# A change to a kernel

A Trainium2 kernel in raw Bass. Each change is traced through the code before it is run; then its result is given, and at the end why.

## The inputs

The reference program's inputs, by name, type and shape:

~~~text
x: float32 [8, 256, 512]
ctx_2048: float32 [8, 256, 512]
L0_attn_Wq: float32 [16, 512, 32]
L0_attn_bq: float32 [16, 32]
L0_attn_Wk: float32 [16, 512, 32]
L0_attn_bk: float32 [16, 32]
L0_attn_Wv: float32 [16, 512, 32]
L0_attn_bv: float32 [16, 32]
L0_attn_Wo: float32 [512, 512]
L0_attn_bo: float32 [512]
L0_xattn_ssm_kernel: float32 [32, 512]
L0_xattn_D: float32 [32]
L0_ffn_router_weight: float32 [8, 512]
L0_ffn_gate_up_proj: float32 [8, 704, 512]
L0_ffn_down_proj: float32 [8, 512, 352]
L0_ffn_sh_gate_w: float32 [1408, 512]
L0_ffn_sh_up_w: float32 [1408, 512]
L0_ffn_sh_down_w: float32 [512, 1408]
L0_ffn_shared_gate_w: float32 [1, 512]
L1_attn_Wq: float32 [512, 512]
L1_attn_bq: float32 [512]
L1_attn_Wk: float32 [512, 128]
L1_attn_bk: float32 [128]
L1_attn_Wv: float32 [512, 128]
L1_attn_bv: float32 [128]
L1_attn_Wo: float32 [512, 512]
L1_attn_bo: float32 [512]
L1_xattn_Wq: float32 [512, 512]
L1_xattn_bq: float32 [512]
L1_xattn_Wk: float32 [512, 512]
L1_xattn_bk: float32 [512]
L1_xattn_Wv: float32 [512, 512]
L1_xattn_bv: float32 [512]
L1_xattn_Wo: float32 [512, 512]
L1_xattn_bo: float32 [512]
L1_ffn_w_gate: float32 [2048, 512]
L1_ffn_w_up: float32 [2048, 512]
L1_ffn_w_down: float32 [512, 2048]
~~~

## The kernel

This version passes the check below. Parts that the changes do not touch are left out, as marked.

~~~python
from contextlib import ExitStack
import numpy as np
import concourse.bass as bass
from concourse import mybir
from concourse.alu_op_type import AluOpType as ALU
F32 = mybir.dt.float32
F32R = mybir.dt.float32r
BF16 = mybir.dt.bfloat16
I32 = mybir.dt.int32
F8 = mybir.dt.float8e4
ACT = mybir.ActivationFunctionType
AX_X = mybir.AxisListType.X
# ... lines 13 to 29 left out
        self.eng, self.sem, self.it, self.n, self.k = eng, sem, it, per_iteration, 0
# ... lines 31 to 34 left out
    def after(self, k=None):
# ... lines 36 to 50 left out
    def sem(self, name):
        self.sems.append(self.nc.alloc_semaphore(name=f"{self.tag}_{name}"))
        return self.sems[-1]
# ... lines 54 to 79 left out
            nc.gpsimd.tensor_copy(c.ident16[:, :], c.ident[:, :]).then_inc(c.filled, 1)
def wait(eng, sem, count):
    if not isinstance(count, int) or count > 0:
        eng.wait_ge(sem, count)
def attention(nc, c, tag, kind, x_in, x_out, w, zero_x=None, zero_y=None):
    gqa, cross = kind == "gqa", kind == "cross"
    causal = not cross
    scale = 1.0 if gqa else DH ** -0.5
    out_scale = D ** -0.5 if gqa else 1.0
    KV = 4 * DH if gqa else D
    J = DH // 2
    with ExitStack() as ctx:
        room = Room(nc, ctx, tag)
        sb, sem = room.sb, room.sem
        names = ["wq", "wkv", "wo"] if gqa else ["wv", "wq", "wk", "wo"]
        width = {"wq": D, "wk": D, "wv": D, "wkv": 2 * KV, "wo": D}
        W = {n: (sb(n + "_hi", [P, KC, width[n]], F32R), sb(n + "_lo", [P, KC, width[n]], F32R)) for n in names}
        stage = sb("stage", [P, 2, KC, D], F32)
        bo_row = sb("bo_row", [P, D], F32)
        if gqa:
            bq_row = sb("bq_row", [P, D], F32)
            bkv_row = sb("bkv_row", [P, 2 * KV], F32)
            cos = sb("cos", [P, NT, J], F32)
            sin = sb("sin", [P, NT, J], F32)
        else:
            bq_col = sb("bq_col", [P, KC], F32)
            bk_col = sb("bk_col", [P, KC], F32)
            bv_row = sb("bv_row", [P, D], F32)
        x_sb = sb("x_sb", [P, NT, D], F32)
        xr_sb = sb("xr_sb", [P, NT, D], F32)
        xT = (sb("xT_hi", [P, KC, T], F32R), sb("xT_lo", [P, KC, T], F32R))
        if cross:
            c_sb = sb("c_sb", [P, KC, T], F32)
            cT = (sb("cT_hi", [P, KC, T], F32R), sb("cT_lo", [P, KC, T], F32R))
        else:
            cT = xT
        qT = sb("qT", [P, KC, T], BF16 if gqa else F32)
        kT = sb("kT", [P, NG, T], BF16 if gqa else F32)
        if gqa:
            q_sb = sb("q_sb", [P, NT, D], F32)
            qc_sb = sb("qc_sb", [P, NT, D], F32)
            qs_sb = sb("qs_sb", [P, NT, D], F32)
            q16 = sb("q16", [P, NT, D], BF16)
            k_sb = sb("k_sb", [P, NT, KV], F32)
            kc_sb = sb("kc_sb", [P, NT, KV], F32)
            ks_sb = sb("ks_sb", [P, NT, KV], F32)
            k16 = sb("k16", [P, NT, NG, HG, DH], BF16)
        v_new = sb("v_new", [P, NT, KV], F32)
        v_sb = sb("v_sb", [P, NT, KV], F32)
        v_last = sb("v_last", [P, NT, KV // NG], F32)
        p_sb = sb("p_sb", [P, 2, HG, NT, T], F32)
        pT_sb = sb("pT_sb", [P, 2, HG, 512], F32)
        nmax = sb("nmax", [P, HG, NT], F32)
        rowsum = sb("rowsum", [P, HG, NT], F32)
        rsum = sb("rsum", [P, 2, HG, NT], F32)
        oT = (sb("oT_hi", [P, KC, T], F32R), sb("oT_lo", [P, KC, T], F32R))
        r_sb = sb("r_sb", [P, NT, D], F32)
        stats = sb("stats", [P, NT, 6], F32)
        mv = sb("mv", [P, NT, 2], F32)
        veps = sb("veps", [P, NT], F32)
        rstd = sb("rstd", [P, NT], F32)
        shift = sb("shift", [P, NT], F32)
        y_sb = sb("y_sb", [P, NT, D], F32)
        s_ps = room.ps("s_ps", [P, HG, 512], F32)
        job_ps = room.ps("job_ps", [P, 2, 512], F32)
        ring_ps = room.ps("ring_ps", [P, 2, 512], F32)
        w_in = [sem(f"w_in{n}") for n in range(len(names))]
        w_hi, w_lo = sem("w_hi"), sem("w_lo")
        small_in = sem("small_in")
        x_loaded, xr_loaded, xr_ready, xr_used = sem("x_loaded"), sem("xr_loaded"), sem("xr_ready"), sem("xr_used")
        c_loaded, c_hi, c_lo = sem("c_loaded"), sem("c_hi"), sem("c_lo")
        job_full = sem("job_full")
        job_hi = sem("job_hi")
        job_done, job_copied = sem("job_done"), sem("job_copied")
        scaled, crossed, rotated = [[sem(f"{n}_{part}") for part in ("q0", "q1", "k0", "k1")] for n in ("scaled", "crossed", "rotated")]
        v_ready, v_last_ready = sem("v_ready"), sem("v_last_ready")
        s_full, max_ready, exp_ready = sem("s_full"), sem("max_ready"), sem("exp_ready")
        normed, o_hi = sem("normed"), sem("o_hi")
        ring_full, dve_emptied, act_emptied = sem("ring_full"), sem("dve_emptied"), sem("act_emptied")
# ... lines 159 to 165 stand in the diff
            zeros_ready, zeroed = sem("zeros_ready"), sem("zeroed")
            rows_x = zero_x.rearrange("(b m p q) d -> b m p q d", b=B, p=P, q=4)
            rows_y = zero_y[2 * TOKENS:2 * TOKENS + B * 2 * P, :].rearrange("(b p q) d -> b p q d", b=B, q=2)
            assert rows_x.shape[1] == 2 and 2 * TOKENS + B * 2 * P >= UNITS * ROWS
        PAIRS = [slice(0, 2), slice(2, 4)]
        keys = [P if causal and tt == 0 else T for tt in range(NT)]
        place = [0, keys[0]]
        if gqa:
            JOBS = [([("Q", 0)], [("Q", 1)]),
                    ([("Y", 0)], [("Y", 1)]),
                    ([("KV", 0)], [("KV", 1), ("N", 0)]),
                    ([("TQ", 0)], [("TK", 0), ("N", 1)])]
            FIRST = [("X", 0), ("X", 1), ("Q", 0), ("Q", 1), ("KV", 0), ("KV", 1), ("TQ", 0), ("TK", 0), ("N", 0), ("N", 1)]
        else:
            JOBS = [([("QK", 0)], [("V", 0)]),
                    ([("Y", 0)], [("Y", 1)]),
                    ([("QK", 1)], [("QK", 2)]),
                    ([("V", 1)], [("QK", 3), ("N", 0), ("N", 1)])]
            FIRST = [("X", 0), ("X", 1), ("V", 0), ("V", 1), ("QK", 0), ("QK", 1), ("QK", 2), ("QK", 3), ("N", 0), ("N", 1)]
        STEADY = [j for step in JOBS for slot in step for j in slot]
        LAST_V = ("KV", 1) if gqa else ("V", 1)
        def copied_of(jobs):
            return sum(what in ("TQ", "TK") for what, i in jobs)
        class Round:
            def __init__(self, b, units=True, has_next=True, has_prev=True, has_x=True):
                self.b, self.units, self.has_next, self.has_prev = b, units, has_next, has_prev
                self.has_x = has_next and has_x
                has = {"Y": has_prev, "N": self.has_x}
                self.jobs = [j for j in (STEADY if units or not has_next else FIRST) if has.get(j[0], has_next)]
                early = len(FIRST) + len(STEADY) - 2
                if not units and has_next:
                    self.base = 0
                elif not has_prev:
                    self.base = len(FIRST)
                elif has_next:
                    self.base = early + (b - 1) * len(STEADY)
                else:
                    self.base = early + (B - 2) * len(STEADY) - 2 + (0 if units else 2)
                c = copied_of(FIRST)
                self.copied = ((b + 1) * c if units or has_next else B * c) if c else 0
                if not units and has_next:
                    self.done_base = 0
                elif not has_prev:
                    self.done_base = len(FIRST) - c
                elif has_next:
                    self.done_base = early - 2 * c + (b - 1) * (len(STEADY) - c)
                else:
                    self.done_base = early - 2 * c + (B - 2) * (len(STEADY) - c) - 2 + (0 if units else 2)
            def count(self, job):
                return self.base + self.jobs.index(job) + 1
            def wait_done(self, eng, n):
                n = max(n, 0)
                by_act = copied_of(self.jobs[:n])
                wait(eng, job_done, self.done_base + n - by_act)
                if gqa:
                    wait(eng, job_copied, self.copied + by_act)
            def done(self, job):
                n = self.jobs.index(job) + 1
                return self.done_base + n - copied_of(self.jobs[:n])
            def done_before(self, job):
                if isinstance(self.b, int) and self.b <= 1:
                    before = FIRST if self.b == 0 else Round(0, has_prev=False).jobs
                elif not self.has_next:
                    before = Round(2, has_x=False).jobs
                else:
                    before = STEADY
                n = before.index(job) + 1
                return self.done_base + (n - copied_of(before[:n]) - (len(before) - copied_of(before)))
            def count_x(self, job):
                return (self.b + (2 if job[0] == "N" else 1)) * NT + job[1] + 1
            def bank(self, job):
                if self.units:
                    return job_ps[:, self.jobs.index(job) % 2, :], 1
                return s_ps[:, self.jobs.index(job) % 4, :], 3
        def rounds(eng, run):
            run(Round(-1, units=False, has_prev=False))
            run(Round(0, has_prev=False))
            run(Round(1))
# ... lines 244 to 281 left out
        def _(sp):
# ... lines 283 to 287 left out
            def run(r):
                if not r.units and r.has_next:
                    load(0)
                    for n, name in enumerate(names):
                        if n >= 2:
                            sp.wait_ge(w_lo, n - 1)
                        sp.dma_start(stage[:, n % 2, :, 0:width[name]],
                                     w[name].rearrange("(k p) n -> p k n", p=P)).then_inc(w_in[n], 16)
                        if n == 0:
                            sp.dma_start(bo_row[:, :], row_of(w["bo"], D)).then_inc(small_in, 16)
                            if gqa:
                                sp.dma_start(bq_row[:, :], row_of(w["bq"], D)).then_inc(small_in, 16)
                                sp.dma_start(bkv_row[:, :], row_of(w["bkv"], 2 * KV)).then_inc(small_in, 16)
                                sp.dma_start(cos[:, :, :], w["cos"].rearrange("(t p) j -> p t j", p=P)).then_inc(small_in, 16)
                                sp.dma_start(sin[:, :, :], w["sin"].rearrange("(t p) j -> p t j", p=P)).then_inc(small_in, 16)
                            else:
                                sp.dma_start(bq_col[:, :], w["bq"].rearrange("(k p) -> p k", p=P),
                                             allow_slow_non_contiguous=True).then_inc(small_in, 16)
                                sp.dma_start(bk_col[:, :], w["bk"].rearrange("(k p) -> p k", p=P),
                                             allow_slow_non_contiguous=True).then_inc(small_in, 16)
                                sp.dma_start(bv_row[:, :], row_of(w["bv"], D)).then_inc(small_in, 16)
                if r.has_x:
                    sp.wait_ge(job_full, r.base if r.units else r.count(("X", 1)))
                    load(r.b + 2)
                if r.units:
                    wait(sp, xr_used, r.b)
                    sp.dma_start(xr_sb[:, :, :], batch_of(x_rows, r.b)).then_inc(xr_loaded, 16)
                    if zero:
                        if isinstance(r.b, int) and r.b == 0:
                            sp.wait_ge(zeros_ready, 1)
                        for m in range(2):
                            sp.dma_start(rows_x[bass.ds(r.b, 1), m].rearrange("o p q d -> (o p) q d"), zeros[:, :, :]).then_inc(zeroed, 16)
                        sp.dma_start(rows_y[bass.ds(r.b, 1)].rearrange("o p q d -> (o p) q d"), zeros[:, 0:2, :]).then_inc(zeroed, 16)
                if r.has_prev:
                    sp.wait_ge(y_ready, r.b)
                    sp.dma_start(batch_of(y_rows, r.b - 1), y_sb[:, :, :]).then_inc(y_stored, 16)
            rounds(sp, run)
            sp.wait_ge(y_stored, 16 * B)
            if zero:
                sp.wait_ge(zeroed, 48 * B)
        @block.gpsimd
        def _(pool):
            if zero:
                nc.gpsimd.memset(zeros[:, :, :], 0.0).then_inc(zeros_ready, 1)
            pool.wait_ge(small_in, 80 if gqa else 64)
            VG = KV // NG
            def run(r):
                b = r.b
                def normalise(g, p, b):
                    pool.wait_ge(inverted, (b * NG + g) * 2 + p + 1)
                    pool.sem_inc(spare, 1)
                    for h in range(HG)[PAIRS[p]]:
                        for tt in range(NT):
                            x = p_sb[:, g % 2, h, tt, 0:keys[tt]]
                            last = nc.gpsimd.tensor_scalar(x, x, rsum[:, g % 2, h, tt:tt + 1], out_scale, ALU.mult, ALU.mult)
                    last.then_inc(normed, 1)
                def context_lo(b):
                    pool.wait_ge(c_hi, b + 1)
                    nc.gpsimd.tensor_tensor(cT[1][:, :, :], c_sb[:, :, :], cT[0][:, :, :].bitcast(F32),
                                            ALU.subtract).then_inc(c_lo, 1)
                def times_sin(part):
                    t = part % NT
                    src, dst, heads = (q_sb, qs_sb, H) if part < NT else (k_sb, ks_sb, NG)
                    pool.wait_ge(job_done, r.done(("Q" if part < NT else "KV", t)))
                    x = src[:, t, :].rearrange("p (h r j) -> p h r j", r=2, j=J)
                    s = dst[:, t, :].rearrange("p (h r j) -> p h r j", r=2, j=J)
                    sn = sin[:, t:t + 1, :].to_broadcast([P, heads, J])
                    nc.gpsimd.tensor_tensor(s[:, :, 0, :], x[:, :, 1, :], sn, ALU.mult)
                    nc.gpsimd.tensor_tensor(s[:, :, 1, :], x[:, :, 0, :], sn, ALU.mult).then_inc(crossed[part], 1)
                def take_values():
                    pool.wait_ge(job_done, r.done_before(LAST_V))
                    if r.has_prev:
                        pool.wait_ge(ring_full, ring_at("out", NG - 2, 0, b - 1)[0] + 1)
                    wait(pool, v_last_ready, b)
                    pool.sem_inc(spare, 1)
                    nc.gpsimd.tensor_copy(v_sb[:, :, 0:KV - VG], v_new[:, :, 0:KV - VG]).then_inc(v_ready, 1)
                    nc.gpsimd.tensor_copy(v_last[:, :, :], v_new[:, :, KV - VG:KV]).then_inc(v_ready, 1)
                def take_last_values():
                    if r.has_prev:
                        pool.wait_ge(ring_full, ring_at("out", NG - 1, 0, b - 1)[0] + 1)
                    pool.wait_ge(v_ready, 2 * b + 2)
                    pool.sem_inc(spare, 1)
                    nc.gpsimd.tensor_copy(v_sb[:, :, KV - VG:KV], v_last[:, :, :]).then_inc(v_last_ready, 1)
# ... lines 371 to 377 stand in the diff
                if not r.units:
                    if r.has_next:
                        if cross:
                            context_lo(0)
                        if gqa:
                            for part in range(4):
                                times_sin(part)
                        if cross:
# ... lines 386 to 391 stand in the diff
                    if g:
                        normalise(g - 1, 1, b)
                    elif r.has_prev:
                        normalise(NG - 1, 1, b - 1)
                    if g == 0:
                        take_values()
                    if g == 1:
# ... lines 399 to 410 stand in the diff
                            times_sin(0)
                        if g == 2:
                            times_sin(3)
                if cross and r.has_x:
                    context_lo(b + 2)
            rounds(pool, run)
        @block.tensor
        def _(pe):
            def run(r):
                b = r.b
                def transposed(out, t, src):
                    for k in range(KC):
                        last = nc.tensor.transpose(out[:, k * P:(k + 1) * P], src[:, t, k * P:(k + 1) * P], c.ident[:, :])
                    return last
                def project_t(out, name, srcT, j):
                    for k in range(KC):
                        last = mm3(nc, out, [a[:, k, j * P:(j + 1) * P] for a in W[name]],
                                   [a[:, k, :] for a in srcT], k == 0, k == KC - 1)
                    return last
                def project(out, name, srcT, t):
                    for k in range(KC):
                        last = mm3(nc, out, [a[:, k, t * P:(t + 1) * P] for a in srcT],
                                   [a[:, k, :] for a in W[name]], k == 0, k == KC - 1)
                    return last
                def turn16(out, src):
                    out = out.bitcast(BF16).rearrange("p (k t) -> p k t", t=T)
                    for t in range(NT):
                        for k in range(KC):
                            last = nc.tensor.transpose(out[:, k, t * P:(t + 1) * P], src[:, t, k * P:(k + 1) * P],
                                                       c.ident16[:, :])
                    return last
                def weights(name):
                    if not r.units:
                        pe.wait_ge(w_lo, names.index(name) + 1)
                def do(job):
                    if job not in r.jobs:
                        return
                    what, i = job
                    out, held = r.bank(job)
                    r.wait_done(pe, r.jobs.index(job) - held)
                    if what in ("V", "QK", "Q", "KV"):
                        if r.units:
                            r.wait_done(pe, 0)
                        else:
                            pe.wait_ge(job_done, r.done(("X", i if what == "V" else 1)))
                    if what in ("X", "N"):
                        if i == 0:
                            pe.wait_ge(x_loaded, (r.count_x(job) - 1) // NT * 16 + 16 if not r.units else b * 16 + 48)
                        last = transposed(out, i, x_sb)
                    elif what == "V":
                        weights("wv")
                        if cross and i == 0:
                            pe.wait_ge(c_lo, b + 2)
                        last = project(out, "wv", cT, i)
                    elif what == "Q":
                        weights("wq")
                        last = project(out, "wq", xT, i)
                    elif what == "KV":
                        weights("wkv")
                        last = project(out[:, 0:2 * KV], "wkv", xT, i)
                    elif what == "Y":
                        weights("wo")
                        if i == 0:
                            wait_emptied(pe, "out", NG - 1, 0, b - 1, back=-1, only_last=True)
                        last = project(out, "wo", oT, i)
                    elif what == "QK":
                        weights("wk")
                        if cross and i == 0:
                            pe.wait_ge(c_lo, b + 2)
                        project_t(out[:, 0:T], "wq", xT, i)
                        last = project_t(out[:, T:2 * T], "wk", cT, i)
                    elif what == "TQ":
                        for part in range(2):
                            pe.wait_ge(rotated[part], b + 2)
                        last = turn16(out, q16[:, :, :])
                    elif what == "TK":
                        for part in range(2, 4):
                            pe.wait_ge(rotated[part], b + 2)
                        last = turn16(out, k16[:, :, :, :, :].rearrange("p t g h d -> p t (g h d)"))
                    last.then_inc(job_full, 1)
                def scores(g):
                    if g == 0 and not r.has_prev:
                        r.wait_done(pe, 0)
                    if gqa and g == 0:
                        pe.wait_ge(job_copied, r.copied)
                    if not gqa:
                        pe.wait_ge(job_done, r.done_before(("QK", g)))
                    for pairs in ([[0], [1]] if gqa else [[0, 1]]):
# ... lines 499 to 520 left out
                def values(g, b):
# ... lines 522 to 527 left out
                    for s in range(NT):
# ... lines 529 to 531 left out
                        for h in range(HG):
                            v0 = g * DH if gqa else (g * HG + h) * DH
# ... lines 534 to 537 left out
                if not r.units:
                    if r.has_prev:
# ... lines 540 to 548 left out
                for g in range(NG):
                    if r.has_prev or not out_at(g)[1]:
                        values(out_at(g)[0], b - out_at(g)[1])
                    scores(g)
                    for n, slot in enumerate(JOBS[g]):
                        if r.has_prev or not turned_at(g)[1]:
# ... lines 555 to 559 left out
        def _(act):
            def run(r):
# ... lines 562 to 602 left out
                if not r.units:
                    if r.has_prev:
# ... lines 605 to 607 left out
                    if r.has_next:
                        if cross:
                            split_context(0)
                        for n, name in enumerate(names):
# ... lines 612 to 614 left out
                            if n == 0:
                                split_x(("X", 0))
                                split_x(("X", 1))
                                act.wait_ge(small_in, 80 if gqa else 64)
                        if cross:
                            split_context(1)
                        if gqa:
# ... lines 622 to 626 left out
                for g in range(NG):
                    for p in range(2):
                        exponentials(g, p)
                        if r.has_prev or not turned_at(g)[1]:
# ... lines 631 to 638 left out
                if r.has_prev:
# ... lines 640 to 642 left out
        def _(dve):
            def run(r):
                b = r.b
                def empty(job):
                    if job not in r.jobs or job[0] in ("TQ", "TK"):
                        return
                    what, i = job
                    ps, _ = r.bank(job)
                    dve.wait_ge(job_full, r.count(job))
                    if what in ("X", "N"):
                        dve.wait_ge(job_hi, r.count_x(job))
                        dst = [a[:, :, i * P:(i + 1) * P] for a in xT]
                        last = nc.vector.tensor_tensor(dst[1], ps.rearrange("p (k t) -> p k t", t=P),
                                                       dst[0].bitcast(F32), ALU.subtract)
                    elif what == "QK":
                        nc.vector.tensor_scalar(qT[:, i, :], ps[:, 0:T], bq_col[:, i:i + 1], scale, ALU.add, ALU.mult)
                        last = nc.vector.tensor_scalar(kT[:, i, :], ps[:, T:2 * T], bk_col[:, i:i + 1], None, ALU.add)
                    elif what == "V":
                        wait(dve, v_ready, 2 * b + 2)
                        last = nc.vector.tensor_tensor(v_new[:, i, :], ps, bv_row[:, :], ALU.add)
                    elif what == "Q":
                        last = nc.vector.tensor_tensor(q_sb[:, i, :], ps, bq_row[:, :], ALU.add)
                    elif what == "KV":
                        wait(dve, v_ready, 2 * b + 2)
                        for dst, n in ((k_sb, slice(0, KV)), (v_new, slice(KV, 2 * KV))):
                            last = nc.vector.tensor_tensor(dst[:, i, :], ps[:, n], bkv_row[:, n], ALU.add)
                    elif what == "Y":
                        if i == 0:
                            dve.wait_ge(xr_ready, b * NT)
                            wait(dve, y_ready, b - 1)
                        last = nc.vector.tensor_tensor(r_sb[:, i, :], ps, xr_sb[:, i, :], ALU.add)
                    last.then_inc(job_done, 1)
                def times_cos(part):
                    t = part % NT
                    dve.wait_ge(job_done, r.done(("Q" if part < NT else "KV", t)))
                    src, dst, heads = (q_sb, qc_sb, H) if part < NT else (k_sb, kc_sb, NG)
                    x = src[:, t, :].rearrange("p (h j) -> p h j", j=J)
                    d = dst[:, t, :].rearrange("p (h j) -> p h j", j=J)
                    nc.vector.tensor_tensor(d, x, cos[:, t:t + 1, :].to_broadcast([P, 2 * heads, J]),
                                            ALU.mult).then_inc(scaled[part], 1)
                def rotate(part):
                    dve.wait_ge(crossed[part], b + 2)
                    dve.wait_ge(scaled[part], b + 2)
                    t = part % NT
                    for i, op in ((0, ALU.subtract), (1, ALU.add)):
                        if part < NT:
                            some = [a[:, t, :].rearrange("p (h r j) -> p h r j", r=2, j=J)[:, :, i, :]
                                    for a in (q16, qc_sb, qs_sb)]
                            last = nc.vector.tensor_tensor(*some, op)
                        else:
                            some = [a[:, t, :].rearrange("p (g r j) -> p g r j", r=2, j=J)[:, :, i, :].unsqueeze(2)
                                    .to_broadcast([P, NG, HG, J]) for a in (kc_sb, ks_sb)]
                            last = nc.vector.tensor_tensor(k16[:, t, :, :, i * J:(i + 1) * J], *some, op)
                    last.then_inc(rotated[part], 1)
                def row_max(g):
                    for p, pair in enumerate(PAIRS):
                        dve.wait_ge(s_full, (b * NG + g) * 2 + p + 1)
                        if causal:
                            for tt in range(NT):
                                last = nc.vector.tensor_reduce(nmax[:, pair, tt:tt + 1], s_ps[:, pair, place[tt]:place[tt] + keys[tt]],
                                                               AX_X, ALU.max, negate=True)
                        else:
                            last = nc.vector.tensor_reduce(nmax[:, pair, :], s_ps[:, pair, :].rearrange("p a (t s) -> p a t s", s=T),
                                                           AX_X, ALU.max, negate=True)
                        last.then_inc(max_ready, 1)
                def invert(g, p):
                    dve.wait_ge(exp_ready, (b * NG + g) * 2 + p + 1)
                    nc.vector.reciprocal(rsum[:, g % 2, PAIRS[p], :], rowsum[:, PAIRS[p], :]).then_inc(inverted, 1)
                def copy_turned(g, p, b):
                    h = range(HG)[PAIRS[p]][0]
                    at, bank = ring_at("turned", g, h, b)
                    dve.wait_ge(ring_full, at + 1)
                    nc.vector.tensor_copy(pT_sb[:, g % 2, h, 0:PT_COLS], ring_ps[:, bank, 0:PT_COLS]).then_inc(dve_emptied, 1)
                def split_out(g, b):
                    at, bank = ring_at("out", g, 0, b)
                    dve.wait_ge(ring_full, at + 1)
                    o = ring_ps[:, bank, 0:T]
                    nc.vector.tensor_copy(oT[0][:, g, :], o).then_inc(o_hi, 1)
                    dve.wait_ge(o_hi, b * NG + g + 1)
                    nc.vector.tensor_tensor(oT[1][:, g, :], o, oT[0][:, g, :].bitcast(F32), ALU.subtract).then_inc(dve_emptied, 1)
                def layernorm(stage_of):
                    if not r.has_prev:
# ... lines 725 to 736 stand in the diff
                    elif stage_of == 2:
                        dve.wait_ge(mean_ready, b)
                        nc.vector.tensor_scalar(veps[:, :], mv[:, :, 1], LN_EPS, None, ALU.add).then_inc(var_ready, 1)
                    elif stage_of == 3:
                        dve.wait_ge(rstd_ready, b)
                        nc.vector.scalar_tensor_tensor(shift[:, :], mv[:, :, 0], -1.0, rstd[:, :], ALU.mult,
                                                       ALU.mult).then_inc(shift_ready, 1)
                if not r.units:
                    if r.has_prev:
                        split_out(NG - 2, b - 1)
                        copy_turned(NG - 1, 0, b - 1)
                        copy_turned(NG - 1, 1, b - 1)
                        split_out(NG - 1, b - 1)
                    if r.has_next:
                        for n, name in enumerate(names):
                            dve.wait_ge(w_hi, n + 1)
                            nc.vector.tensor_tensor(W[name][1][:, :, :], stage[:, n % 2, :, 0:width[name]],
                                                    W[name][0][:, :, :].bitcast(F32), ALU.subtract).then_inc(w_lo, 1)
                            if n == 0:
                                empty(("X", 0))
                                empty(("X", 1))
                                dve.wait_ge(small_in, 80 if gqa else 64)
                    for job in r.jobs:
                        if job[0] != "X":
                            empty(job)
                        if job[0] in ("Q", "KV"):
                            times_cos(job[1] + (NT if job[0] == "KV" else 0))
                        if job == ("KV", 1):
                            for part in range(4):
                                rotate(part)
                    if r.has_prev:
                        for i in range(4):
                            layernorm(i)
                    return
                for g in range(NG):
# ... lines 772 to 786 stand in the diff
                                times_cos(NT + job[1])
                        if rope and (g, n) == (0, 1):
                            times_cos(0)
                            times_cos(1)
# ... lines 791 to 801 stand in the diff
LC = D // P
CH, CW = 32, 8
CX = CW + CW // 2 - 1
PAD = P - 1
def convolution(nc, c, tag, x_in, x_out, kernels, gains, keys, strips, route):
    with ExitStack() as outer:
        room = Room(nc, outer, tag)
        sb, sem = room.sb, room.sem
        x_sb = sb("x_sb", [P, B * NT, D], F32)
        qT = sb("qT", [P, LC, CH, CX, B], F32)
        oT = sb("oT", [P, LC, B, CH, CW], F32)
        y_rows = x_out.rearrange("(n p) d -> n p d", p=P)
        N = B * NT
        with ExitStack() as ctx:
            room = Room(nc, ctx, tag + "b")
            sb, sem = room.sb, room.sem
            taps = sb("taps", [CH, PAD + D], F32)
            taps_hl = (sb("taps_hi", [CH, PAD + D], F32R), sb("taps_lo", [CH, PAD + D], F32R))
            gain = sb("gain", [CH, 1], F32)
            x_batches = x_in.rearrange("(b t p) d -> b p t d", p=P, t=NT)
            x_loaded = [sem(f"x_loaded{u}") for u in range(2)]
            turned, copied = sem("turned"), sem("copied")
            taps_in, gained, taps_hi, taps_lo, taps_out = [sem(n) for n in ("taps_in", "gained", "taps_hi", "taps_lo", "taps_out")]
            W = CW * B
            HALF = CW // 2
            COLS = HALF * W + W // 2
            strip = (sb("strip_hi", [P, 2, D], F32R), sb("strip_lo", [P, 2, D], F32R))
            k_sb = sb("k_sb", [P, 2, LC, CX, B], F32)
            kk = sb("kk", [P, 2, LC, COLS], F32)
            kk_hl = (sb("kk_hi", [P, 2, LC, COLS], F32R), sb("kk_lo", [P, 2, LC, COLS], F32R))
            ROWS_SB = HALF + 1
            terms = sb("terms", [P, LC, ROWS_SB * W], F32)
            y_ps = room.ps("y_ps", [P, 2, LC, 512], F32)
            t_ps = [y_ps[:, u, 0, :].rearrange("p (k t) -> p k t", t=P) for u in range(2)]
            strip_in = [sem(f"strip_in{u}") for u in range(2)]
            k_in = [sem(f"k_in{u}") for u in range(2)]
            wrapped = sem("wrapped")
            multiplied, hi, lo = sem("multiplied"), sem("hi"), sem("lo")
            y_full, weighted, closed = sem("y_full"), sem("weighted"), sem("closed")
            threes, twos, one, summed = sem("threes"), sem("twos"), sem("one"), sem("summed")
            block = ctx.enter_context(nc.Block())
            def windows(ap, first, count):
                return bass.AP(ap.tensor, ap.offset + first * B, [list(d) for d in ap.ap[:-1]] + [[B, count], [1, W]])
            @block.sync
            def _(sp):
                def keys_of(h, u):
                    sp.dma_start(k_sb[:, u].rearrange("p k i b -> p (k i b)"),
                                 keys[bass.ds(h, 1)].rearrange("o p k i b -> (o p) (k i b)")).then_inc(k_in[u], 16)
                sp.dma_start(taps[:, :], kernels).then_inc(taps_in, 16)
                sp.dma_start(gain[:, :], gains.rearrange("(h o) -> h o", o=1)).then_inc(taps_in, 16)
                for u in range(2):
                    sp.dma_start(x_sb[:, u * NT:(u + 1) * NT, :], x_batches[u]).then_inc(x_loaded[u], 16)
                    keys_of(u, u)
                with sp.Fori(1, B // 2) as i:
                    for u in range(2):
                        b = i * 2 + u
                        sp.wait_ge(x_loaded[u], i * 16)
                        sp.dma_start(x_sb[:, bass.ds(b * NT, NT), :],
                                     x_batches[bass.ds(b, 1)].rearrange("o p t d -> (o p) t d")).then_inc(x_loaded[u], 16)
                sp.wait_ge(taps_lo, 1)
                for a in range(2):
                    sp.dma_start(strips[a], taps_hl[a][:, :].bitcast(F32)).then_inc(taps_out, 16)
                with sp.Fori(1, CH // 2) as i:
                    for u in range(2):
                        h = i * 2 + u
                        sp.wait_ge(multiplied, h - 1)
                        keys_of(h, u)
                sp.wait_ge(taps_out, 32)
            @block.gpsimd
            def _(pool):
                pool.wait_ge(taps_in, 32)
                nc.gpsimd.tensor_tensor(taps[:, PAD:PAD + 1], taps[:, PAD:PAD + 1], gain[:, :], ALU.add).then_inc(gained, 1)
                pool.wait_ge(taps_hi, 1)
                nc.gpsimd.tensor_tensor(taps_hl[1][:, :], taps[:, :], taps_hl[0][:, :].bitcast(F32), ALU.subtract).then_inc(taps_lo, 1)
                def multiply(h, times, u):
                    pool.wait_ge(k_in[u], times * 16 + 16)
                    pool.wait_ge(lo, h + 1)
                    k = k_sb[:, u].rearrange("p k i b -> p k (i b)")
                    nc.gpsimd.tensor_tensor(kk[:, u, :, 0:HALF * W].rearrange("p k (d n) -> p k d n", n=W),
# ... lines 881 to 1006 left out
            before = sb("before", [P, P], BF16)
# ... lines 1008 to 1208 left out
        sb, ps, sem = room.sb, room.ps, room.sem
# ... lines 1210 to 1281 left out
        sb, sem = room.sb, room.sem
# ... lines 1283 to 1347 left out
def moe(nc, c, tag, x_in, x_out, w, sorted_x, sorted_y, shared_sum, mx_weights, mx_quantised, route):
# ... lines 1349 to 1352 left out
        sb, sem = room.sb, room.sem
# ... lines 1354 to 1521 left out
        sb, sem = room.sb, room.sem
# ... lines 1523 to 1655 left out
    with ExitStack() as ctx:
        room = Room(nc, ctx, tag + "g")
        sb, sem = room.sb, room.sem
# ... lines 1659 to 1683 left out
        def _(pool):
# ... lines 1685 to 1689 left out
            def root(m):
                pool.wait_ge(var_ready, m + 1)
                two = slice(2 * m, 2 * m + 2)
                nc.gpsimd.tensor_tensor(rstd[:, two], veps[:, two], c.half[:, 0:2], ALU.pow).then_inc(rstd_ready, 1)
            LAG = 3
            for m in range(N // 2 + LAG):
# ... lines 1696 to 1698 left out
                if m >= LAG:
                    root(m - LAG)
# ... lines 1701 to 1757 left out
def mx_ffn(nc, c, tag, x_in, x_out, weights):
# ... lines 1759 to 1761 left out
    with ExitStack() as outer:
# ... lines 1763 to 1814 left out
        with ExitStack() as ctx:
# ... lines 1816 to 1849 left out
            measured, averaged, idle = sem("measured"), sem("averaged"), sem("idle")
# ... lines 1851 to 1886 left out
            def _(pool):
# ... lines 1888 to 1892 left out
                def steps(n, u, twice_before=True, after=True):
                    for j in range(NJ):
# ... lines 1895 to 1897 left out
                        if j == 1 and twice_before:
                            root(n - 2)
                def root(n):
                    pool.wait_ge(var_ready, n + 1)
                    nc.gpsimd.tensor_tensor(rstd[:, :], veps[:, :], c.half[:, 0:1], ALU.pow).then_inc(rstd_ready, 1)
# ... lines 1903 to 1910 left out
                root(N - 2)
                root(N - 1)
# ... lines 1913 to 2011 left out
            def _(dve):
# ... lines 2013 to 2028 left out
                def clamp(a, sems, s):
                    dve.wait_ge(sems["divided"], s + 1)
                    dve.sem_inc(idle, 1)
                    nc.vector.tensor_scalar(q8[:, a, :], fine[:, a, :], 7.5 / 64, -7.5 / 64, ALU.min, ALU.max,
                                            saturate=False).then_inc(sems["clamped"], 1)
                def rescale(a, sems, s, dst, done):
                    dve.wait_ge(sems["clamped"], s + 1)
                    dve.sem_inc(idle, 1)
# ... lines 2037 to 2041 left out
                def rescale_chunk(n, j):
                    wait(dve, i_copied, n * NJ + j - 1)
                    dve.sem_inc(idle, 1)
                    rescale(j % 2, i_step, n * NJ + j, iq[:, j, :], i_quant)
                def rescale_x(n):
                    wait(dve, x_turned, n)
                    dve.sem_inc(idle, 1)
# ... lines 2049 to 2056 left out
                def average(n):
                    dve.wait_ge(measured, n + 1)
                    dve.sem_inc(idle, 1)
# ... lines 2060 to 2165 left out
def build(nc, dram, out):
    with ExitStack() as ctx:
# ... lines 2168 to 2181 left out
        attention(nc, c, "gqa", "gqa", x[3], x[4], part("gqa_"))
        attention(nc, c, "cross", "cross", x[4], x[5], part("cross_"))
        mx_ffn(nc, c, "mx", x[5], x[6], mx_quantised)
def kernel(**inputs):
# ... lines 2186 to 2189 left out
    for prefix, laid_out in (("mha_", attention_layout("mha", a)), ("conv_", convolution_layout(a)),
                             ("moe_", moe_layout(a)), ("gqa_", attention_layout("gqa", a)),
# ... lines 2192 to 2201 left out
~~~

## The check

Each version is built for the chip and then run in the instruction-level simulator with its race detector on. The run must end, and the outputs must be finite and agree with the reference within bounds. A version can fail by a data race, a semaphore race, a deadlock, NaN or inf, wrong values, a read of memory that it has not written, or a refusal by the build. The simulator fills memory that was never written with NaN and refuses most reads of bytes that still belong to an earlier tile.

## Change 1, to the kernel above

~~~diff
--- before.py
+++ after.py
@@ -159,7 +159,7 @@
         stats_ready, var_ready, rstd_ready = sem("stats_ready"), sem("var_ready"), sem("rstd_ready")
         y_ready, y_stored = sem("y_ready"), sem("y_stored")
         inverted, mean_ready, shift_ready = sem("inverted"), sem("mean_ready"), sem("shift_ready")
-        spare = sem("spare")
+        spare, idle = sem("spare"), sem("idle")
         zero = zero_x is not None
         if zero:
             zeros = sb("zeros", [P, 4, D], F32)
@@ -371,7 +371,7 @@
                 def root():
                     pool.wait_ge(var_ready, b)
                     nc.gpsimd.tensor_tensor(rstd[:, :], veps[:, :], c.half[:, 0:NT], ALU.pow).then_inc(rstd_ready, 1)
-                def residual():
+                def residual(b):
                     pool.wait_ge(xr_loaded, 16 * b + 16)
                     for t in range(NT):
                         nc.gpsimd.tensor_tensor(xr_sb[:, t, :], xr_sb[:, t, :], bo_row[:, :], ALU.add).then_inc(xr_ready, 1)
@@ -386,6 +386,8 @@
                             context_lo(1)
                     if r.has_prev:
                         normalise(NG - 1, 1, b - 1)
+                        if gqa:
+                            residual(b - 1)
                         root()
                     return
                 for g in range(NG):
@@ -399,12 +401,14 @@
                         take_last_values()
                         if gqa and r.has_next:
                             times_sin(1)
+                    if g == 0 and gqa and r.has_prev:
+                        residual(b - 1)
+                    if g == 3 and not gqa:
+                        residual(b)
                     if g == 2 and gqa and r.has_next:
                         times_sin(2)
-                    if g == 3:
-                        if r.has_prev:
-                            root()
-                        residual()
+                    if g == 3 and r.has_prev:
+                        root()
                     normalise(g, 0, b)
                     if gqa and r.has_next:
                         if g == 0:
@@ -725,12 +729,13 @@
                         return
                     if stage_of == 0:
                         dve.wait_ge(job_done, r.done(("Y", NT - 1)))
+                        dve.sem_inc(xr_used, 1)
                         for t in range(NT):
                             last = nc.vector.bn_stats(stats[:, t, :], r_sb[:, t, :])
                         last.then_inc(stats_ready, 1)
                     elif stage_of == 1:
                         dve.wait_ge(stats_ready, b)
-                        dve.sem_inc(xr_used, 1)
+                        dve.sem_inc(idle, 1)
                         for t in range(NT):
                             last = nc.vector.bn_aggr(mv[:, t, :], stats[:, t, :])
                         last.then_inc(mean_ready, 1)
@@ -772,15 +777,14 @@
                     if r.has_prev or not out_at(g)[1]:
                         split_out(out_at(g)[0], b - out_at(g)[1])
                     row_max(g)
-                    if g == 3:
-                        layernorm(2)
                     rope = gqa and r.has_next
                     for n, slot in enumerate(JOBS[g]):
                         if r.has_prev or not turned_at(g)[1]:
                             copy_turned(turned_at(g)[0], n, b - turned_at(g)[1])
+                        if rope and (g, n) == (3, 0):
+                            rotate(2)
+                            rotate(3)
                         invert(g, n)
-                        if rope and (g, n) == (3, 0):
-                            rotate(3)
                         for job in slot:
                             empty(job)
                             if rope and job[0] == "KV":
@@ -791,11 +795,11 @@
                         if rope and (g, n) == (1, 1):
                             rotate(0)
                             rotate(1)
-                    if g == 2:
-                        layernorm(0)
-                        layernorm(1)
-                        if rope:
-                            rotate(2)
+                        if (g, n) == (2, 0):
+                            layernorm(0)
+                        if (g, n) == (3, 0):
+                            layernorm(1)
+                            layernorm(2)
                     if g == 3:
                         layernorm(3)
             rounds(dve, run)
~~~

### Trace

1. Hunks in order.
 - `idle = sem("idle")`: one new semaphore per attention call.
 - `residual(b)` takes the batch as an argument; it touches `xr_sb`, `xr_loaded`, `xr_ready`.
 - Pool, closing round: for gqa, `residual(b - 1)` goes between `normalise` and `root()`.
 - Pool, unit rounds: gqa runs `residual(b - 1)` at g 0, the others `residual(b)` at g 3, now ahead of `root()`.
 - DVE `layernorm`: `sem_inc(xr_used, 1)` moves from stage 1 to stage 0; stage 1 increments `idle` instead.
 - DVE unit rounds: `layernorm(2)` leaves the start of g 3; `rotate(2)` and `rotate(3)` go to (3, 0), before `invert`.
 - DVE: `layernorm(0)` moves to the end of (2, 0), and stages 1 and 2 to the end of (3, 0). Stage 3 stays at the end of g 3.

2. New semaphore. The Trainium skill's overview page gives 256 semaphores per NeuronCore. Counting the names in `attention` gives about sixty for one call, and `Room.sem` records each in `self.sems`. The release lines are left out, yet one name per call is small growth. `idle` is incremented only by DVE and nothing waits on it, so no wait can be met by the wrong increment. The tag prefix keeps it apart from the `idle` of `mx_ffn`.

3. Which batch does the gqa residual serve? The consumer is `dve.wait_ge(xr_ready, b * NT)` before Y 0 of round b, and Y of round b belongs to batch b-1. With NT = 2:
 - Round 0: `r.has_prev` is false, so no residual and no Y.
 - Round 1: `residual(0)` waits `xr_loaded` 16, increments to 2; Y waits 2.
 - Round 5: `residual(4)` waits 80, increments to 10; Y waits 10.
 - Closing round B: `residual(B-1)` waits 16B, increments to 2B; Y waits 2B.
 The preparing round -1 has no `has_prev`, so `residual(-2)` never occurs. Every batch is added once, and each count agrees exactly.

4. Can the xr load overtake its reader now that `xr_used` rises earlier? SP does `wait(sp, xr_used, r.b)` and then loads batch b over `xr_sb`. The increment follows `dve.wait_ge(job_done, r.done(("Y", NT - 1)))`. Each `empty` ends in `last.then_inc(job_done, 1)` on DVE, and the vector engine's operations are one in-order stream; the count through Y 1 covers Y 0 as well. In STEADY for gqa the order is Q0, Q1, Y0, Y1, KV0, ..., so `done(Y1)` is `done_base` + 4, and for the others QK0, V0, Y0, Y1 also gives `done_base` + 4. The reads by `nc.vector.tensor_tensor(r_sb[:, i, :], ps, xr_sb[:, i, :], ALU.add)` are therefore complete. `bn_stats` reads `r_sb`, not `xr_sb`, so moving the increment ahead of it releases nothing still in use. Pool's in-place writes are complete too, because Y 0 waited for them through `xr_ready`.

5. Could a load of batch b satisfy Pool's wait for batch b-1? `residual(b-1)` waits 16b. The load of b is issued only after `xr_used` reaches b, hence after Y of round b, hence after that very residual. One DMA is in flight on `xr_loaded` at a time, and its full 16 is required, as the Trainium skill's DMA page demands. Likewise `xr_used` cannot reach b+1 before SP has passed its wait for b. No wait has two candidate increments.

6. Does the early gqa residual block Pool? In round b at g 0 it waits for a load SP issues in round b-1 after `xr_used` ≥ b-1, raised by DVE at (2, 0) of round b-1. Pool has by then passed g 2 and g 3 of round b-1, and SP's other waits in the unit rounds before that load are on `job_full` and on older `y_ready` counts. The inner lines of `load` are left out, and the change leaves them alone. No backward edge appears.

7. Does the swap of residual and root at g 3 block mha or cross? `residual(b)` needs `xr_used` = b from DVE (2, 0), reached after `invert(2, 0)` and `empty` of QK 1. Pool order before it is `normalise(2, 0)`, then `normalise(2, 1)`; neither waits on anything DVE does after `residual`. SP then loads without needing `rstd`. `root()` follows with `wait_ge(var_ready, b)`.

8. `var_ready` now comes at the end of (3, 0), while Pool holds `normalise(3, 0, b)` behind `root()`. Is anything before it on DVE dependent on that normalise? The sequence is `split_out`, `row_max(3)`, `copy_turned`, the rotates, `invert(3, 0)`, `empty(JOBS[3][0])`, then stages 1 and 2. `turned_at` and `out_at` are left out; the closing round's `split_out(NG - 2)`, `copy_turned(NG - 1, ...)` and `split_out(NG - 1)` show that turning lags one group and values two. So (3, 0) copies group 2's first pair, normalised at Pool g 2. `invert(3, 0)` waits `exp_ready`; the exponentials' lines are left out, but they come before the normalise that consumes their output through `inverted`. V 1 waits `v_ready` 2b+2, given at Pool g 0. No cycle. After (3, 0), DVE's (3, 1) copies its head of group 2's second pair, already normalised before `root()`, and stage 3 waits `rstd_ready`, which `root` supplies.

9. Rotates before `invert(3, 0)`. `rotate(3)` waits `crossed[3]`, from `times_sin(3)` after `normalise(2, 0)` on Pool; that waits on KV 1, emptied by DVE in (2, 1). `rotate(2)` waits `crossed[2]`, from `times_sin(2)` at g 2, needing KV 0 of (2, 0). `scaled` comes from `times_cos` after each KV job. All precede g 3. The consumer TK sits in slot (3, 1) and waits both `rotated[2]` and `rotated[3]` at b+2, so `k16` is complete first. The rewrite of `k16` is later than before against the previous TK, and the next round's KV 0 comes after the rotates in DVE's stream, so `kc_sb` and `ks_sb` are not overwritten early.

10. Layernorm data. The vector page warns that program order does not make a read after write safe. Stage 1 waits `stats_ready` ≥ b, stage 2 `mean_ready` ≥ b, stage 3 `rstd_ready` ≥ b; the adjacency of stages 1 and 2 is covered by `dve.wait_ge(mean_ready, b)`. Overwriting `mv` and `stats` is behind Y 0's `wait(dve, y_ready, b - 1)`, still at g 1; `veps` was read by a root whose `rstd_ready` DVE waited for. The closing round calls the stages 0 to 3 in order, and its `residual` precedes `root`, so Y gets its input before `var_ready` is awaited.

11. Weighing. No operand, shape or PSUM bank is new. The riskiest access is SP's earlier overwrite of `xr_sb`, closed by `dve.wait_ge(job_done, r.done(("Y", NT - 1)))` directly ahead of the increment; next is the shifted gqa batch index, closed by `xr_ready` at `b * NT`. Residual doubt lies in the left-out lines of ACT and PE. The forecast is a pass.

Verdict before the run: it passes the check (chance of passing: 90 in 100).

### Result

The version passed the check. It also gave the right result on a Trainium2 chip.

## Why change 1 passed

A near version deadlocked:

~~~text
DeadlockException: Deadlock detected!
simulate(): machine quiescent with 22 timeline(s) still parked — deadlock:
  core 0 I-10078: parked on SemWait { wait: SyncWait { sync_type: semaphore, id: 137, ant_name: Some("gqa_ring_full"), wait_mode: sem_ge_imm, wait_value: Some(32), wait_reg: None }, receive_overhead_ns: 8 }
  core 0 I-10631: parked on SemWait { wait: SyncWait { sync_type: semaphore, id: 137, ant_name: Some("gqa_ring_full"), wait_mode: sem_ge_imm, wait_value: Some(31), wait_reg: None }, receive_overhead_ns: 7 }
[cut]
~~~

From that version to this one:

~~~diff
--- before.py
+++ after.py
@@ -160,5 +160,5 @@
         y_ready, y_stored = sem("y_ready"), sem("y_stored")
         inverted, mean_ready, shift_ready = sem("inverted"), sem("mean_ready"), sem("shift_ready")
-        spare = sem("spare")
+        spare, idle = sem("spare"), sem("idle")
         zero = zero_x is not None
         if zero:
@@ -372,5 +372,5 @@
                     pool.wait_ge(var_ready, b)
                     nc.gpsimd.tensor_tensor(rstd[:, :], veps[:, :], c.half[:, 0:NT], ALU.pow).then_inc(rstd_ready, 1)
-                def residual():
+                def residual(b):
                     pool.wait_ge(xr_loaded, 16 * b + 16)
                     for t in range(NT):
@@ -387,4 +387,6 @@
                     if r.has_prev:
                         normalise(NG - 1, 1, b - 1)
+                        if gqa:
+                            residual(b - 1)
                         root()
                     return
@@ -400,6 +402,8 @@
                         if gqa and r.has_next:
                             times_sin(1)
-                    if g == (2 if gqa else 3):
-                        residual()
+                    if g == 0 and gqa and r.has_prev:
+                        residual(b - 1)
+                    if g == 3 and not gqa:
+                        residual(b)
                     if g == 2 and gqa and r.has_next:
                         times_sin(2)
@@ -726,4 +730,5 @@
                     if stage_of == 0:
                         dve.wait_ge(job_done, r.done(("Y", NT - 1)))
+                        dve.sem_inc(xr_used, 1)
                         for t in range(NT):
                             last = nc.vector.bn_stats(stats[:, t, :], r_sb[:, t, :])
@@ -731,5 +736,5 @@
                     elif stage_of == 1:
                         dve.wait_ge(stats_ready, b)
-                        dve.sem_inc(xr_used, 1)
+                        dve.sem_inc(idle, 1)
                         for t in range(NT):
                             last = nc.vector.bn_aggr(mv[:, t, :], stats[:, t, :])
~~~

The risk is a circle through `xr_sb`. SP loads batch b only after `wait(sp, xr_used, r.b)`, Pool adds to it only after `pool.wait_ge(xr_loaded, 16 * b + 16)`, and DVE raises `xr_used`.

In the near version gqa's `residual()` for batch b stood at g 2, ahead of `normalise(2, 0, b)`, while `xr_used` rose in `layernorm(1)`, at the end of (3, 0). To get there DVE must pass `copy_turned` at (3, 0), which waits on `gqa_ring_full` for group 2's turned probabilities. PE can turn those only after the normalise that Pool held behind `residual()`. Round 0 escapes, since a count of zero skips SP's wait; round 1 should be the first to stick.

The message shows waits for `gqa_ring_full` at 32 and 31, which fits; the rest is cut and the ring lines are left out, so which wait is which is likely, not named.

In the passing version `if g == 0 and gqa and r.has_prev:` with `residual(b - 1)` waits for a load released in the previous round, and `dve.sem_inc(xr_used, 1)` sits in stage 0, at the end of (2, 0), which needs only group 1's turned tiles. Either move alone was not run. The rule, from the code: an in-order engine must not wait for a load whose release lies behind its own later work.

The trace in hindsight. The forecast was right. Step 6 decided it: the gqa residual at g 0 of round b waits for a load released at (2, 0) of round b-1, so no backward edge remains. Step 7 closes the same circle for mha and cross, and step 4 shows the earlier `xr_used` is still behind both Y reads.

Step 2 is false in "about sixty": the printed names give 49 for gqa, 50 for the others and 52 with `zero`, leaving out any in unprinted lines; the limit is untouched.

Step 9 is half false in "The rewrite of `k16` is later than before": `rotate(2)` moved later, but `rotate(3)` moved ahead of `invert(3, 0)`, so its half of `k16` is rewritten earlier in DVE's stream. This does no harm, since DVE has by then waited in the same round for the `job_full` count of Q 0, which comes after the previous TK.

Step 8 took the lags from the closing round and rested on left-out `turned_at`, `out_at` and the exponentials; step 6 on the left-out inside of `load`. The pass settles these for the simulated schedule, and the chip run gave the right result.

To carry over. When a buffer's release or the work that waits for its reload moves within a software-pipelined round, follow the chain from the waiting engine through the load to the release, and check that the release does not need work queued behind that wait.
